# A change to a kernel

A Trainium2 kernel in raw Bass. Each change is traced through the code before it is run; then its result is given, and at the end why.

## The inputs

From the reference program:

~~~python
kernel_name = 'mk_macaron_d2_jaxref_r8_13ceb9'
~~~

The reference program's inputs, by name, type and shape:

~~~text
L0_attn_x: float32 [8, 256, 128]
L0_attn_w_qkv: float32 [384, 128]
L0_attn_b_qkv: float32 [384]
L0_attn_w_lepe: float32 [128, 1, 3]
L0_attn_b_lepe: float32 [128]
L0_ffn_router_w: float32 [64, 128]
L0_ffn_w_gate: float32 [64, 128, 96]
L0_ffn_w_up: float32 [64, 128, 96]
L0_ffn_w_down: float32 [64, 96, 128]
L0_ffn_ws_gate_up: float32 [128, 192]
L0_ffn_ws_down: float32 [96, 128]
L1_attn_Wq: float32 [128, 1024]
L1_attn_bq: float32 [1024]
L1_attn_Wk: float32 [128, 1024]
L1_attn_Wv: float32 [128, 1024]
L1_attn_Wproj: float32 [1024, 128]
L1_attn_bproj: float32 [128]
L1_attn_Wr: float32 [128, 160]
L1_attn_br: float32 [160]
L1_attn_b_nd: float32 [10, 128]
L1_ffn_Wg: float32 [128, 8]
L1_ffn_bg: float32 [8]
L1_ffn_W1: float32 [8, 128, 512]
L1_ffn_b1: float32 [8, 512]
L1_ffn_W2: float32 [8, 512, 128]
L1_ffn_b2: float32 [8, 128]
~~~

## The kernel

This version passes the check below. Parts that the changes do not touch are left out, as marked.

~~~python
from contextlib import ExitStack
import numpy as np
import concourse.bass as bass
from concourse import mybir
F32 = mybir.dt.float32
BF16 = mybir.dt.bfloat16
I32 = mybir.dt.int32
F32R = mybir.dt.float32r
ALU = mybir.AluOpType
ACT = mybir.ActivationFunctionType
AX = mybir.AxisListType
ds = bass.ds
P = 128
BATCH = 8
SEQ = 256
TOKENS = BATCH * SEQ
TILES = TOKENS // P
BLOCK = 512
EPS = 1e-5
E0, TOP0, F0, CAPACITY = 64, 8, 96, 64
E1, F1 = 8, 512
FC1 = F1 // P
class Chain:
    def __init__(self, sem, start=0):
        self.sem, self.n = sem, start
    def on(self, ins):
        self.n += 1
        ins.then_inc(self.sem, 1)
        return self.n
class Core:
    def __init__(self, nc, ctx):
        self.nc, self.ctx = nc, ctx
        self.stage_sems = []
        self.indirect_sems = [ctx.enter_context(nc.semaphore(f"indirect{i}")) for i in range(8)]
        self.indirect_counts = [0] * 8
    def sem(self, name):
        s = self.ctx.enter_context(self.nc.semaphore(name))
        self.stage_sems.append(s)
        return s
    def indirect(self, totals):
        own = [(self.indirect_sems[i], self.indirect_counts[i]) for i in range(len(totals))]
        for i, n in enumerate(totals):
            self.indirect_counts[i] += n
        return own
def wait_sent(eng, sent, n):
    sem, before = sent
    eng.wait_ge(sem, before + n)
def bcast(ap, n):
    return ap.unsqueeze(len(ap.shape)).to_broadcast(list(ap.shape) + [n])
def constants(core):
    nc, ctx = core.nc, core.ctx
    core.x = ctx.enter_context(nc.sbuf_tensor("x", [P, TILES, P], F32))
    core.ident = ctx.enter_context(nc.sbuf_tensor("ident", [P, P], F32))
    core.identb = ctx.enter_context(nc.sbuf_tensor("identb", [P, P], BF16))
    core.tri = ctx.enter_context(nc.sbuf_tensor("tri", [P, P], BF16))
    core.ones = ctx.enter_context(nc.sbuf_tensor("ones", [P, P], BF16))
    core.psum = ctx.enter_context(nc.psum_tensor("psum", [P, 8, 512], F32))
    core.bank = [core.psum[:, i, :] for i in range(8)]
    core.const_filled = core.sem("const_filled")
    core.const_ready = core.sem("const_ready")
    def pool(eng):
        eng.memset(core.ident[:, :], 0.0).then_inc(core.const_filled, 1)
        eng.memset(core.identb[:, :], 0.0).then_inc(core.const_filled, 1)
        eng.memset(core.tri[:, :], 1.0).then_inc(core.const_filled, 1)
        eng.memset(core.ones[:, :], 1.0).then_inc(core.const_ready, 1)
        eng.wait_ge(core.const_filled, 3)
        for m in (core.ident, core.identb):
            eng.affine_select(out=m[:, :], in_=m[:, :], compare_op=ALU.not_equal, fill=1.0,
                              base=0, pattern=[[-1, P]], channel_multiplier=1).then_inc(core.const_ready, 1)
        eng.affine_select(out=core.tri[:, :], in_=core.tri[:, :], compare_op=ALU.is_ge, fill=0.0,
                          base=0, pattern=[[1, P]], channel_multiplier=-1).then_inc(core.const_ready, 1)
    return pool
class LayerNorm:
    def __init__(self, core, ctx, name, xn=None):
        nc = core.nc
        self.core = core
        sb = lambda n, s, d=F32: ctx.enter_context(nc.sbuf_tensor(f"{name}_{n}", s, d))
        self.xn = sb("xn", [P, TILES, P]) if xn is None else xn
        self.xnT = sb("xnT", [P, TOKENS])
# ... lines 80 to 92 left out
    def vector(self, dve):
        c = Chain(self.chain)
        def step(ins):
            dve.wait_ge(c.sem, c.on(ins))
# ... lines 97 to 107 left out
        step(dve.tensor_tensor(t, rstd, rstd, ALU.mult))
        step(dve.tensor_tensor(t, t, ve, ALU.mult))
        step(dve.tensor_scalar(t, t, -0.5, 1.5, ALU.mult, ALU.add))
        step(dve.tensor_tensor(rstd, rstd, t, ALU.mult))
        for t in range(TILES):
            dve.tensor_scalar(self.xn[:, t, :], x[:, t, :], self.mean_var[:, t, 0:1], self.rstd[:, t:t + 1],
                              ALU.subtract, ALU.mult).then_inc(self.xn_ready, 1)
    def tensor(self, pe):
        for t in range(TILES):
            pe.wait_ge(self.xn_ready, t + 1)
            last = pe.transpose(self.ps[t // 4][:, P * (t % 4):P * (t % 4) + P], self.xn[:, t, :],
                                self.core.ident[:, :])
            if t % 4 == 3:
                last.then_inc(self.turned, 1)
    def scalar(self, act):
        act.wait_ge(self.var_ready, 1)
        act.activation(self.std[:, :], self.ve[:, :], ACT.Sqrt).then_inc(self.std_ready, 1)
        for q in range(4):
            act.wait_ge(self.turned, q + 1)
            act.activation(self.xnT[:, 512 * q:512 * q + 512], self.ps[q][:, :], ACT.Copy).then_inc(self.xnT_ready, 1)
# ... lines 128 to 133 left out
    pe.matmul(out, lhs[1], rhs[0], start=start, stop=False)
    pe.matmul(out, lhs[0], rhs[1], start=False, stop=False)
    return pe.matmul(out, lhs[0], rhs[0], start=False, stop=stop)
def mixture_one(core, name, ctx, w):
    nc = core.nc
# ... lines 139 to 151 stand in the diff
    rows = sb("rows", [P, K, TILES, ROW])
    ln = LayerNorm(core, ctx, name, xn=rows[:, 0, :, 0:P])
    empty = sb("empty", [P, ROW])
    wg = sb("wg", [P, E1])
    bg = sb("bg", [P, E1])
    logit = sb("logit", [P, TILES, 2 * E1])
    top = sb("top", [P, TILES, 8])
    repl = sb("repl", [P, TILES, 2 * E1])
    taken = sb("taken", [P, TILES, E1])
    sel = sb("sel", [P, TILES, E1], BF16)
    chosen = sb("chosen", [P, E1], BF16)
    chosen_f = sb("chosen_f", [P, E1])
    lower = sb("lower", [P, E1, E1])
    fill = sb("fill", [P, E1])
    cmp = sb("cmp", [P, E1, E1])
    tiles_of = sb("tiles_of", [P, E1])
# ... lines 168 to 177 stand in the diff
    lowp = sb("lowp", [P, TILES])
    slot = sb("slot", [P, K, TILES], I32)
    most = sb("most", [P, TILES])
    ex = sb("ex", [P, TILES, E1])
    total = sb("total", [P, TILES])
# ... lines 183 to 196 stand in the diff
    ps_logit = bank[7].rearrange("p (a n) -> p a n", a=4)
    ps_rank = bank[4][:, 0:P]
    ps_count = bank[5][:, 0:E1]
    sem = lambda n: core.sem(f"{name}_{n}")
# ... lines 201 to 204 left out
    lower_ready = sem("lower_ready")
# ... lines 206 to 211 left out
    chosen_ready = sem("chosen_ready")
    ranked = sem("ranked")
    counted = sem("counted")
    experts_ready = sem("experts_ready")
# ... lines 216 to 223 stand in the diff
    h_done = sem("h_done")
    relu_done = sem("relu_done")
    y_done = sem("y_done")
    y_ready = sem("y_ready")
    back_loaded = [sem(f"back_loaded{i}") for i in range(4)]
    def sync(sp):
        sp.dma_start(wg[:, :], w["Wg"]).then_inc(loaded, 16)
        sp.dma_start(bg[:, :], w["bg"].unsqueeze(0).to_broadcast([P, E1])).then_inc(loaded, 16)
        sp.wait_ge(empty_filled, 2)
# ... lines 233 to 259 stand in the diff
    def gpsimd(pool):
        pool.memset(empty[:, 0:P], 0.0).then_inc(empty_filled, 1)
        pool.iota(empty[:, P:ROW].bitcast(I32), [[0, ROW - P]], base=NOWHERE, channel_multiplier=0).then_inc(empty_filled, 1)
        pool.iota(rows[:, :, :, P:P + 1].rearrange("p k t n -> p k (t n)").bitcast(I32), [[1, K], [K, TILES]], base=0,
                  channel_multiplier=K * TILES).then_inc(numbered, 1)
        pool.memset(rows[:, :, :, P + 1:ROW], 0.0).then_inc(numbered, 1)
        pool.memset(logit[:, :, E1:2 * E1], ABSENT).then_inc(absent_filled, 1)
        pool.memset(lower[:, :, :], 1.0).then_inc(lower_filled, 1)
        pool.iota(fill[:, :], [[SLOTS, E1]], base=0, channel_multiplier=0,
# ... lines 269 to 274 stand in the diff
        pool.wait_ge(emptied, 16)
        pool.wait_ge(numbered, 2)
        pool.wait_ge(rows_doubled, 1)
        pool.wait_ge(slots_ready, 2)
        for k in range(K):
            for t in range(TILES):
                pool.indirect_dma_start(slots_dram[:, :], bass.IndirectOffsetOnAxis(ap=slot[:, k, t:t + 1], axis=0),
                                        rows[:, k, t, :], None, bounds_check=PASSES * SLOTS - 1,
# ... lines 283 to 293 stand in the diff
        for q in range(4):
            pe.wait_ge(ln.xnT_ready, q + 1)
            for i in range(4 * q, 4 * q + 4):
                last = pe.matmul(ps_logit[:, i // 4, E1 * (i % 4):E1 * (i % 4) + E1], ln.xnT[:, P * i:P * i + P],
                                 wg[:, :], start=True, stop=True)
# ... lines 299 to 304 stand in the diff
                             stop=(d == TILES - 1), skip_group_check=True)
# ... lines 306 to 334 stand in the diff
            if i + 1 < PASSES:
                turn(i + 1)
            hidden(i)
            if i >= 1:
                down(i - 1)
        down(PASSES - 1)
    def scalar(act):
        ln.scalar(act)
        act.wait_ge(ln.xn_ready, TILES)
# ... lines 344 to 357 stand in the diff
        def step(ins):
            dve.wait_ge(c_.sem, c_.on(ins))
        def over_tiles(ap):
            return ap.unsqueeze(1).to_broadcast([P, TILES, E1])
        dve.wait_ge(logits_done, 1)
        dve.wait_ge(absent_filled, 1)
        step(dve.tensor_tensor(logit[:, :, 0:E1].rearrange("p (a b) e -> p a b e", b=4),
                               ps_logit[:, :, 0:4 * E1].rearrange("p a (b e) -> p a b e", b=4),
                               bg[:, :].unsqueeze(1).unsqueeze(1).to_broadcast([P, 4, 4, E1]), ALU.add))
# ... lines 367 to 370 left out
        step(dve.memset(top[:, :, K:8], ABSENT))
        for t in range(TILES):
            last = dve.match_replace(repl[:, t, :], top[:, t, :], logit[:, t, :], TAKEN)
        step(last)
        dve.tensor_scalar(sel[:, :, :], repl[:, :, 0:E1], 1.0e38, None, ALU.is_gt).then_inc(sel_ready, 1)
        step(dve.tensor_scalar(taken[:, :, :], repl[:, :, 0:E1], 1.0e38, None, ALU.is_gt))
        step(dve.tensor_reduce(chosen_f[:, :], taken[:, :, :].rearrange("p t e -> p e t"), AX.X, ALU.add))
# ... lines 378 to 384 stand in the diff
        step(dve.tensor_tensor(cmp[:, :, :], lower[:, :, :], tiles_of[:, :].unsqueeze(1).to_broadcast([P, E1, E1]),
                               ALU.mult))
        step(dve.tensor_reduce(first_tile[:, :], cmp[:, :, :], AX.X, ALU.add))
        step(dve.tensor_scalar(offset[:, :], first_tile[:, :], float(SLOTS), None, ALU.mult))
        dve.wait_ge(ranked, 1)
        step(dve.tensor_tensor(place[:, :, :], ps_rank.rearrange("p (t e) -> p t e", e=E1), over_tiles(offset[:, :]),
                               ALU.add))
        step(dve.tensor_tensor(place[:, :, :], place[:, :, :], taken[:, :, :], ALU.mult))
        dve.tensor_reduce(both[:, :], place[:, :, :], AX.X, ALU.add)
        step(dve.tensor_reduce(high[:, :], place[:, :, :], AX.X, ALU.max))
        dve.tensor_scalar(slot[:, 1, :], high[:, :], -1.0, None, ALU.add).then_inc(slots_ready, 1)
        step(dve.tensor_tensor(lowp[:, :], both[:, :], high[:, :], ALU.subtract))
# ... lines 397 to 405 stand in the diff
        step(dve.tensor_reduce(den[:, :], ex[:, :, :], AX.X, ALU.add))
# ... lines 407 to 429 stand in the diff
                xT_out(i + 1)
# ... lines 431 to 436 stand in the diff
                for t in range(4 * q, 4 * q + 4):
                    last = dve.scalar_tensor_tensor(core.x[:, t, :], back[:, t, k, :], weight[:, k, t:t + 1],
                                                    core.x[:, t, :], ALU.mult, ALU.add)
                step(last)
    return dict(sync=sync, gpsimd=gpsimd, tensor=tensor, scalar=scalar, vector=vector)
def mixture_zero(core, name, ctx, w):
    nc = core.nc
    sb = lambda n, s, d=F32: ctx.enter_context(nc.sbuf_tensor(f"{name}_{n}", s, d))
    ln = LayerNorm(core, ctx, name)
    bank = core.bank
# ... lines 447 to 449 left out
    WSLOTS = 10
    QUADS = E0 // WE
    CE = BLOCK // CAPACITY
# ... lines 453 to 461 left out
    ex = sb("ex", [P, TILES, E0])
# ... lines 463 to 465 left out
    base = sb("base", [P, TILES, E0])
# ... lines 467 to 471 left out
    count = sb("count", [1, 1], I32)
    zeros = sb("zeros", [P, BLOCK], BF16)
# ... lines 474 to 477 left out
    S = sb("S", [P, RING, BLOCK], BF16)
# ... lines 479 to 481 left out
    act_s = sb("act_s", [F0, 2, BLOCK])
    hT = sb("hT", [F0, 2, BLOCK])
# ... lines 484 to 489 left out
    ST = sb("ST", [P, RING, BLOCK])
    summed = sb("summed", [P, P])
    sem = lambda n: core.sem(f"{name}_{n}")
# ... lines 493 to 501 left out
    weights_ready = sem("weights_ready")
# ... lines 503 to 514 left out
    w_loaded = [sem(f"w_loaded{i}") for i in range(WSLOTS)]
# ... lines 516 to 520 left out
    y_done = sem("y_done")
# ... lines 522 to 540 left out
    def sync(sp):
# ... lines 542 to 544 left out
        sp.dma_start(number[:, :], w["slot_number"].unsqueeze(0).to_broadcast([P, CAPACITY])).then_inc(loaded, 16)
        for q in range(QUADS):
            s = q % WSLOTS
            if q >= WSLOTS:
                sp.wait_ge(y_done, q - WSLOTS + 1)
            sp.dma_start(wgu[s][:, :, :], w["gate_up"][:, WE * q:WE * q + WE, :]).then_inc(w_loaded[s], 16)
            sp.dma_start(wd[s][:, :, :], w["down"][:, WE * q:WE * q + WE, :]).then_inc(w_loaded[s], 16)
    def gpsimd(pool):
        pool.memset(zeros[:, :], 0.0).then_inc(filled, 1)
        pool.memset(place[:, TILES, :], 0.0).then_inc(filled, 1)
        for i, (value, rest, parts) in enumerate(three_parts):
            for k, (full, out) in enumerate(((value, rest), (rest, parts[2]))):
                pool.wait_ge(rounded, 2 * i + (k + 1))
                pool.tensor_tensor(out, full, parts[k], ALU.subtract).then_inc(cut, 1)
# ... lines 559 to 562 left out
    def tensor(pe):
# ... lines 564 to 571 left out
        def shared(q):
            gate, up = bank[2 * (q % 2)], bank[2 * (q % 2) + 1]
            xq = ln.xnT[:, BLOCK * q:BLOCK * q + BLOCK]
            if q >= 2:
                pe.wait_ge(sh_added, q - 1)
            pe.matmul(gate[0:F0, :], wsgu[:, 0:F0], xq, start=True, stop=True)
            pe.matmul(up[0:F0, :], wsgu[:, F0:2 * F0], xq, start=True, stop=True).then_inc(sh_gu, 1)
        def shared_out(q):
            pe.wait_ge(sh_h, q + 1)
            for t in range(4):
                last = pe.matmul(bank[2 * (q % 2)][:, P * t:P * t + P], hT[:, q % 2, P * t:P * t + P], wsd[:, :],
# ... lines 583 to 590 left out
        for h in range(2):
            m = mask[:, 8 * h:8 * h + 8, :].rearrange("p t e -> p (t e)")
            pe.matmul(bank[4 + h], core.tri[:, :], m, start=True, stop=True)
            last = pe.matmul(bank[6 + h], core.ones[:, :], m, start=True, stop=True)
# ... lines 595 to 602 left out
        n = pe.value_load(count[0:1, 0:1], min_val=1, max_val=TILES)
# ... lines 604 to 606 left out
        for half in range(2):
# ... lines 608 to 612 left out
            with pe.Fori(0, n) as t:
                for k in range(HALF):
                    pe.wait_ge(s_made[half], t * HALF + (k + 1))
                    for i in range(3):
                        pe.matmul(bank[k], xpart[:, i, ds(t, 1), :].rearrange("p t n -> p (t n)"), S[:, k, :],
                                  start=False, stop=False, skip_group_check=True)
                    for j in range(WP):
                        p = (half * HALF + k) * WP + j
                        rhs = wpart[:, ds(t, 1), 2 * p:2 * p + 2, :].rearrange("p t e i -> p (t e i)")
# ... lines 622 to 628 left out
        def gate_up(q):
            s = q % WSLOTS
            pe.wait_ge(w_loaded[s], 32 * (q // WSLOTS + 1))
# ... lines 632 to 639 left out
        def turn_hidden(q):
# ... lines 641 to 643 left out
            for j in range(2):
                last = pe.transpose(turned_bank(q)[:, P * j:P * j + P], hidden[:, q % 2, j, :], core.ident[:, :])
            last.then_inc(h_turned, 1)
        def down(q):
# ... lines 648 to 657 left out
            last.then_inc(y_done, 1)
# ... lines 659 to 696 left out
    def scalar(act):
        def copy(out, in_):
            return act.activation(out, in_, ACT.Copy)
# ... lines 700 to 703 left out
        act.activation(ex[:, :, :], ex[:, :, :], ACT.Exp).then_inc(exp_done, 1)
# ... lines 705 to 709 left out
        for q in range(4):
# ... lines 711 to 714 left out
            if q == 1:
                round_part(0, 1)
                act.wait_ge(weights_ready, 1)
# ... lines 718 to 721 left out
        n = act.value_load(count[0:1, 0:1], min_val=1, max_val=TILES)
        for k in range(2 * HALF):
            act.wait_ge(gathered, k + 1)
            act.activation(XT[:, BLOCK * k:BLOCK * k + BLOCK], bank[k % HALF], ACT.Copy).then_inc(xt_ready, 1)
# ... lines 726 to 738 left out
        with act.Fori(0, n) as t:
            for k in range(CHUNKS):
                act.wait_ge(c_turned, t * CHUNKS + (k + RING + 1))
                act.wait_ge(combined, t * CHUNKS + (k + 1))
                copy(ST[:, k % RING, :].bitcast(F32R), bank[k % RING].bitcast(BF16)[:, 0:BLOCK]).then_inc(st_ready, 1)
    def vector(dve):
        ln.vector(dve)
        c = Chain(chain)
        def step(ins):
            dve.wait_ge(c.sem, c.on(ins))
        def shared_hidden(q):
# ... lines 750 to 752 left out
            dve.tensor_tensor(hT[:, q % 2, :], act_s[:, q % 2, :], bank[2 * (q % 2) + 1][0:F0, :],
                              ALU.mult).then_inc(sh_h, 1)
        def shared_add(q):
            dve.wait_ge(sh_y, q + 1)
            xq = core.x[:, 4 * q:4 * q + 4, :]
            dve.scalar_tensor_tensor(xq, bank[2 * (q % 2)].rearrange("p (t n) -> p t n", n=P), 0.5, xq,
                                     ALU.mult, ALU.add).then_inc(sh_added, 1)
        most, den = (col[:, i, :] for i in range(2))
        dve.wait_ge(logits_done, 1)
        for h in range(2):
            lg = bank[4 + h].rearrange("p (t e) -> p t e", e=E0)
            step(dve.tensor_reduce(most[:, 8 * h:8 * h + 8], lg, AX.X, ALU.max))
            step(dve.tensor_tensor(ex[:, 8 * h:8 * h + 8, :], lg, bcast(most[:, 8 * h:8 * h + 8], E0), ALU.subtract))
        dve.sem_inc(shifted, 1)
        dve.wait_ge(exp_done, 1)
        for i in range(TILES):
            last = dve.max(top[:, i, :], ex[:, i, :])
        step(last)
        shared_hidden(0)
        for i in range(TILES):
            last = dve.match_replace(repl[:, i, :], top[:, i, :], ex[:, i, :], -1.0)
# ... lines 774 to 778 left out
        step(dve.scalar_tensor_tensor(weight[:, :, :], repl[:, :, :], 0.0, ex[:, :, :], ALU.is_lt, ALU.mult))
        step(dve.tensor_reduce(den, top[:, :, :], AX.X, ALU.add))
        step(dve.reciprocal(den, den))
        step(dve.tensor_scalar(den, den, 0.5, None, ALU.mult))
        step(dve.tensor_tensor(weight[:, :, :], weight[:, :, :], bcast(den, E0), ALU.mult))
        dve.sem_inc(weights_ready, 1)
# ... lines 785 to 787 left out
        step(dve.memset(base[:, 0, :], 0.0))
        for i in range(TILES - 1):
            tot = bank[6 + i // 8][:, E0 * (i % 8):E0 * (i % 8) + E0]
            step(dve.tensor_tensor(base[:, i + 1, :], base[:, i, :], tot, ALU.add))
        step(dve.tensor_reduce(room[:, 0, :], base[0:1, :, :], AX.X, ALU.min))
        step(dve.tensor_scalar(room[:, 1, :], room[:, 0, :], float(CAPACITY), None, ALU.is_lt))
        step(dve.tensor_reduce(count_f[:, :], room[:, 1, :], AX.X, ALU.add))
# ... lines 795 to 797 left out
        for h in range(2):
            cum = bank[4 + h].rearrange("p (t e) -> p t e", e=E0)
            bh = base[:, 8 * h:8 * h + 8, :]
            step(dve.tensor_tensor(bh, bh, cum, ALU.add))
        step(dve.scalar_tensor_tensor(base[:, :, :], base[:, :, :], float(CAPACITY), base[:, :, :], ALU.is_le, ALU.mult))
        step(dve.tensor_tensor(place[:, 0:TILES, :], base[:, :, :], mask[:, :, :], ALU.mult))
# ... lines 804 to 806 left out
        n = dve.value_load(count[0:1, 0:1], min_val=1, max_val=TILES)
        def make_chunk(t, k, slot):
            return dve.tensor_tensor(S[:, slot, :].rearrange("p (t e n) -> p t e n", t=1, n=CAPACITY),
                                     bcast(place[:, ds(t, 1), CE * k:CE * k + CE], CAPACITY),
                                     number[:, :].unsqueeze(1).unsqueeze(1).to_broadcast([P, 1, CE, CAPACITY]),
                                     ALU.is_equal)
# ... lines 813 to 820 left out
        step(dve.tensor_reduce(wboth[:, :, :], bank[4][:, 0:6 * PAIRS].rearrange("p (q e i) -> p q e i", e=2, i=3),
                               AX.X, ALU.add))
# ... lines 823 to 827 left out
        def take_hidden(q):
# ... lines 829 to 831 left out
            dve.tensor_tensor(hidden[:, q % 2, :, :], gate[:, q % 2, :, :], gate_up_bank(q)[:, :, F0:2 * F0],
                              ALU.mult).then_inc(h_ready, 1)
        def take_turned(q):
            dve.wait_ge(h_turned, q + 1)
            if q >= 2:
                dve.wait_ge(y_done, q - 1)
            dve.tensor_copy(hiddenT[:, q % 2, :], turned_bank(q)).then_inc(hT_ready, 1)
        def take_outputs(g):
            dve.wait_ge(y_done, 2 * g + 2)
# ... lines 841 to 843 left out
            dve.tensor_tensor(ys_group(g), y_bank(g).rearrange("p (q n) -> p q n", n=P), bcast(wslot[:, p], P),
                              ALU.mult).then_inc(ys_ready, 1)
# ... lines 846 to 856 left out
        with dve.Fori(0, n) as t:
# ... lines 858 to 862 left out
            dve.tensor_reduce(summed[:, :], bank[6][:, 0:2 * P].rearrange("p (i n) -> p n i", i=2), AX.X,
                              ALU.add).then_inc(sum_read, 1)
            dve.wait_ge(sum_read, t + 2)
            xt = core.x[:, ds(t, 1), :].rearrange("p t n -> p (t n)")
# ... lines 867 to 872 left out
def attention_zero(core, name, ctx, w):
    nc = core.nc
    sb = lambda n, s, d=F32: ctx.enter_context(nc.sbuf_tensor(f"{name}_{n}", s, d))
    ln = LayerNorm(core, ctx, name)
    bank = core.bank
    SCALE = float(1.0 / np.sqrt(D0))
# ... lines 879 to 892 left out
    vT = sb("vT", [P, BLOCK])
    lT = sb("lT", [P, TOKENS])
# ... lines 895 to 941 left out
    def sync(sp):
        sp.dma_start(wqkv[:, :, :], w["w_qkv"]).then_inc(loaded, 16)
        sp.dma_start(bqkv[:, :, :], w["b_qkv"].unsqueeze(0).to_broadcast([P, 3, P])).then_inc(loaded, 16)
# ... lines 945 to 949 left out
    def gpsimd(pool):
# ... lines 951 to 959 left out
        pool.affine_select(out=select[:, :, :], in_=select[:, :, :], compare_op=ALU.not_equal, fill=1.0, base=0,
                           pattern=[[-1, H0], [0, P]], channel_multiplier=1).then_inc(filled, 1)
        pool.wait_ge(filled, 8)
        pool.affine_select(out=select[:, :, :], in_=select[:, :, :], compare_op=ALU.not_equal, fill=1.0, base=-H0,
                           pattern=[[-1, H0], [0, P]], channel_multiplier=1).then_inc(consts, 1)
# ... lines 965 to 980 left out
    def stack_batch(copy, b):
        s = b % 2
        t = slice(2 * b, 2 * b + 2)
        for a, copies in enumerate((
# ... lines 985 to 987 left out
            for i, slots in copies:
# ... lines 989 to 991 left out
                last = copy(dst, src.unsqueeze(2).to_broadcast([P, 2 * H0, n, D0]))
# ... lines 993 to 1002 left out
    def tensor(pe):
# ... lines 1004 to 1042 left out
        def turn_out(b, s, g, following=False):
# ... lines 1044 to 1049 left out
            for qt in range(2):
                last = pe.transpose(bank[7][:, P * qt:P * qt + P], OT[:, g % 2, P * qt:P * qt + P], core.ident[:, :])
            last.then_inc(o_turned, 1)
        def turn_convolution(b, s):
            pe.wait_ge(o_added, b * 4 + 1)
            pe.wait_ge(v_staged, b + 1)
            for qt in range(2):
                last = pe.transpose(bank[7][:, P * qt:P * qt + P], lTs[s][:, P * qt:P * qt + P], core.ident[:, :])
# ... lines 1058 to 1092 left out
        for q in range(4):
# ... lines 1094 to 1104 left out
            pe.matmul(bank[7], wqkv[:, 2, :], ln.xnT[:, BLOCK * q:BLOCK * q + BLOCK],
# ... lines 1106 to 1131 left out
    def scalar(act):
        def copy(out, in_):
            return act.activation(out, in_, ACT.Copy)
# ... lines 1135 to 1151 left out
        for q in range(4):
# ... lines 1153 to 1158 left out
            act.activation(part[0][:, :, 4 * q:4 * q + 4, :], z[:, :, :, :], ACT.Copy).then_inc(rounded, 1)
            act.wait_ge(rest_ready, 2 * q + 1)
            act.activation(part[1][:, :, 4 * q:4 * q + 4, :], rest[:, :, :, :], ACT.Copy).then_inc(rounded, 1)
# ... lines 1162 to 1173 left out
    def vector(dve):
        ln.vector(dve)
        c = Chain(chain)
        def step(ins):
            dve.wait_ge(c.sem, c.on(ins))
        dve.wait_ge(loaded, 7 * 16)
        for q in range(4):
# ... lines 1181 to 1183 left out
            for i in range(2):
                step(dve.tensor_tensor(z[:, i, :, :], bank[4 + i].rearrange("p (t n) -> p t n", n=P),
                                       bqkv[:, i, :].unsqueeze(1).to_broadcast([P, 4, P]), ALU.add))
# ... lines 1187 to 1242 left out
        def finish_group(b, s, g):
# ... lines 1244 to 1247 left out
            dve.tensor_tensor(attn[:, :, :, :], o[:, :, :, 0:D0], bcast(rden[:, :, :], D0), ALU.mult).then_inc(o_scaled, 1)
# ... lines 1249 to 1284 left out
RH = 8
ZW = 3 * SPAN
MASKED = 1e9
def attention_one(core, name, ctx, w):
    nc = core.nc
    sb = lambda n, s, d=F32: ctx.enter_context(nc.sbuf_tensor(f"{name}_{n}", s, d))
    ln = LayerNorm(core, ctx, name)
    bank = core.bank
    RSCALE = float(D1) ** -0.5
    GH = RH // 2
# ... lines 1295 to 1314 left out
    SLOTS = 4
# ... lines 1316 to 1324 left out
    flat = X1[0][:, :, :].rearrange("p h n -> p (h n)")
# ... lines 1326 to 1343 left out
    x_turned = [[core.sem(f"{name}_x_turned{i}{c}") for c in range(2)] for i in range(2)]
# ... lines 1345 to 1372 left out
    def sync(sp):
# ... lines 1374 to 1378 left out
        sp.dma_start(bp_row[:, :], w["bproj"].unsqueeze(0).to_broadcast([P, P])).then_inc(loaded, 16)
# ... lines 1380 to 1387 left out
        for s in range(2):
            for q in range(2):
                rows = z[s][q].ap().rearrange("(p h n) -> p h n", h=H1, n=ZW)
                for side in ((2 * SPAN,), (0, 2 * SPAN))[q]:
                    sp.dma_start(rows[:, :, side:side + SPAN],
                                 pad[:, :].unsqueeze(1).to_broadcast([P, H1, SPAN])).then_inc(pads_written, 16)
        for b in range(BATCH):
            s = b % 2
            for c in range(2):
# ... lines 1397 to 1408 left out
                for q in range(2):
                    turned = bass.AP(z[s][q], RH * c * ZW + 2 * SPAN - 1 - SPAN * q,
                                     [[H1 * ZW - 1, P], [ZW, RH], [1, SPAN * (q + 1)]])
                    sp.dma_start((X0, X1)[q][s][:, heads, :], turned).then_inc(x_turned[s][c], 16)
    def gpsimd(pool):
# ... lines 1414 to 1420 left out
        def split(b):
            if b >= 2:
                pool.wait_ge(piece_done, (b - 1) * PIECES)
            full, high, rest = ln.xnT[:, SEQ * b:SEQ * b + SEQ], xs[0][:, b % 2, :], xs[1][:, b % 2, :]
            high_part(pool.tensor_copy, high, full).then_inc(xs_high, 1)
            pool.wait_ge(xs_high, b + 1)
            rest_part(pool, rest, full, high).then_inc(xs_ready, 1)
# ... lines 1428 to 1435 left out
    def normalise(eng, b, h):
# ... lines 1437 to 1440 left out
        eng.tensor_scalar(pr[:, o, P:3 * P], pr[:, o, P:3 * P], rinv[:, o, 1:2], None, ALU.mult).then_inc(pn_ready, 1)
# ... lines 1442 to 1553 left out
    def store_piece(eng, is_act, b, kind):
# ... lines 1555 to 1564 left out
        elif which == "G":
# ... lines 1566 to 1568 left out
            first = RH * c + GH * half
# ... lines 1570 to 1584 left out
    def scalar(act):
# ... lines 1586 to 1588 left out
        for raw, parts in cuts:
            high_part(lambda out, in_: act.activation(out, in_, ACT.Copy), parts[0], raw).then_inc(w_high, 1)
        act.wait_ge(prep, 2)
        def probabilities(n):
            o = n % SLOTS
            act.wait_ge(l_ready, n + 1)
            if n >= SLOTS:
                act.wait_ge(p_turned, n - SLOTS + 1)
# ... lines 1597 to 1600 left out
        def take_turned(n):
# ... lines 1602 to 1604 left out
            act.activation(PT[:, n % TSLOTS, :], bank[2 + n % 2][:, 0:3 * P], ACT.Copy).then_inc(pT_ready, 1)
        def take_values(m):
# ... lines 1607 to 1610 left out
            act.activation(AT[:, c, :], bank[4 + 3 * (c % 2)][:, 0:SEQ], ACT.Copy).then_inc(aT_ready, 1)
# ... lines 1612 to 1625 left out
    def vector(dve):
        ln.vector(dve)
        dve.wait_ge(loaded, LOADS * 16)
        dve.tensor_scalar(bq[:, 1, :], bq[:, 0, :], -RSCALE, None, ALU.mult).then_inc(prep, 1)
# ... lines 1630 to 1633 left out
        dve.tensor_tensor(core.x[:, :, :], core.x[:, :, :],
                          bp_row[:, :].unsqueeze(1).to_broadcast([P, TILES, P]), ALU.add).then_inc(prep, 1)
        dve.wait_ge(prep, 2)
        def logits(b, h):
# ... lines 1638 to 1640 left out
            if n >= SLOTS:
                dve.wait_ge(p_ready, n - SLOTS + 1)
            if h % RH == 0:
                dve.wait_ge(x_turned[s][h // RH], 32 * (b // 2 + 1))
# ... lines 1645 to 1649 left out
        def invert(b, h):
            n = b * H1 + h
            dve.wait_ge(p_ready, n + 1)
            if POOL_NORMALISES and n >= SLOTS:
                dve.wait_ge(pn_ready, n - SLOTS + 1)
            dve.reciprocal(rinv[:, n % SLOTS, :], sums[:, n % SLOTS, :]).then_inc(inv_ready, 1)
# ... lines 1656 to 1677 left out
        core = Core(nc, ctx)
# ... lines 1679 to 1737 left out
    step = np.exp(np.arange(0, D0, 2, dtype=np.float32) * np.float32(-np.log(10000.0) / D0))
# ... lines 1739 to 1774 left out
~~~

## The check

Each version is built for the chip and then run in the instruction-level simulator with its race detector on. The run must end, and the outputs must be finite and agree with the reference within bounds. A version can fail by a data race, a semaphore race, a deadlock, NaN or inf, wrong values, a read of memory that it has not written, or a refusal by the build. The simulator fills memory that was never written with NaN and refuses most reads of bytes that still belong to an earlier tile.

## Change 1, to the kernel above

~~~diff
--- before.py
+++ after.py
@@ -139,13 +139,12 @@
     sb = lambda n, s, d=F32: ctx.enter_context(nc.sbuf_tensor(f"{name}_{n}", s, d))
     bank = core.bank
     K = 2
-    SLOTS = 256
-    HALVES = SLOTS // P
+    SLOTS = P
     PASSES = K * TOKENS // SLOTS + E1 - 1
     ROW = 132
-    WBUF = 6
-    YBUF = 4
-    GROUPS = ((0, 1), (1, 4), (4, 12), (12, PASSES))
+    YBUF = 6
+    GROUPS = ((0, 2), (2, 8), (8, 22), (22, PASSES))
+    WARM = 18
     ABSENT = -3.0e38
     TAKEN = 3.0e38
     NOWHERE = 1 << 20
@@ -168,10 +167,13 @@
     first_tile = sb("first_tile", [P, E1])
     end_tile = sb("end_tile", [P, E1])
     offset = sb("offset", [P, E1])
-    tile_number = sb("tile_number", [1, PASSES])
-    tile_cmp = sb("tile_cmp", [1, PASSES, E1])
-    tile_sum = sb("tile_sum", [1, PASSES])
+    tile_number = sb("tile_number", [P, PASSES])
+    expert_number = sb("expert_number", [P, E1])
+    tile_cmp = sb("tile_cmp", [P, PASSES, E1])
+    tile_pick = sb("tile_pick", [P, PASSES, E1])
+    tile_sum = sb("tile_sum", [P, PASSES])
     tile_expert = sb("tile_expert", [1, PASSES], I32)
+    tile_bias = sb("tile_bias", [P, FC1, PASSES])
     place = sb("place", [P, TILES, E1])
     both = sb("both", [P, TILES])
     high = sb("high", [P, TILES])
@@ -183,14 +185,15 @@
     den = sb("den", [P, TILES])
     part = sb("part", [P, TILES, E1])
     weight = sb("weight", [P, K, TILES])
-    w1 = [sb(f"w1_{i}", [P, F1]) for i in range(WBUF)]
-    w2 = [sb(f"w2_{i}", [P, FC1, P]) for i in range(WBUF)]
-    b1 = [sb(f"b1_{i}", [P, FC1]) for i in range(WBUF)]
-    b2 = [sb(f"b2_{i}", [P, P]) for i in range(WBUF)]
-    xin = sb("xin", [P, PASSES * HALVES, ROW])
+    w1 = sb("w1", [P, E1, F1])
+    w2 = sb("w2", [P, E1, FC1, P])
+    b1 = sb("b1", [P, E1, FC1])
+    b2 = sb("b2", [E1, P])
+    exT = sb("exT", [E1, TOKENS])
+    xin = sb("xin", [P, PASSES, ROW])
     xT = sb("xT", [P, 2, SLOTS])
     hT = sb("hT", [P, 2, FC1, SLOTS])
-    y = [sb(f"y{i}", [P, HALVES, P]) for i in range(YBUF)]
+    y = [sb(f"y{i}", [P, P]) for i in range(YBUF)]
     back = sb("back", [P, TILES, K, P])
     slots_dram = nc.dram_tensor(f"{name}_slots_dram", [PASSES * SLOTS, ROW], F32)
     back_dram = nc.dram_tensor(f"{name}_back_dram", [K * TOKENS, P], F32)
@@ -216,8 +219,14 @@
     slots_ready = sem("slots_ready")
     shifted = sem("shifted")
     exp_done = sem("exp_done")
-    rows_sent, *y_sent = core.indirect([16 * K * TILES] + [16 * HALVES * len(range(s, PASSES, YBUF)) for s in range(YBUF)])
-    w_loaded = [sem(f"w_loaded{i}") for i in range(WBUF)]
+    rows_sent, *y_sent = core.indirect([16 * K * TILES] + [16 * len(range(s, PASSES, YBUF)) for s in range(YBUF)])
+    w_loaded = sem("w_loaded")
+    weights_ready = sem("weights_ready")
+    ex_turned = sem("ex_turned")
+    exT_ready = sem("exT_ready")
+    b2_done = sem("b2_done")
+    b2_added = sem("b2_added")
+    bias_ready = sem("bias_ready")
     x_loaded = [sem(f"x_loaded{i}") for i in range(len(GROUPS))]
     x_turned = sem("x_turned")
     xT_ready = sem("xT_ready")
@@ -233,27 +242,17 @@
         per = PASSES * SLOTS // P
         sp.dma_start(slots_dram[:, :].rearrange("(p r) n -> p r n", p=P),
                      empty[:, :].unsqueeze(1).to_broadcast([P, per, ROW])).then_inc(emptied, 16)
-        sp.wait_ge(experts_ready, 1)
-        def weights(i):
-            s = i % WBUF
-            if i >= WBUF:
-                sp.wait_ge(y_ready, i - WBUF + 1)
-                sp.wait_ge(relu_done, FC1 * (i - WBUF + 1))
-            e = sp.value_load(tile_expert[0:1, i:i + 1], min_val=0, max_val=E1 - 1)
-            sp.dma_start(w1[s][:, :], w["W1"][ds(e, 1)].rearrange("a d f -> d (a f)")).then_inc(w_loaded[s], 16)
-            sp.dma_start(b1[s][:, :], w["b1"][:, ds(e, 1), :].rearrange("p a c -> p (a c)")).then_inc(w_loaded[s], 16)
-            sp.dma_start(w2[s][:, :, :], w["W2"][ds(e, 1)].rearrange("a (c p) d -> p (a c) d", p=P)).then_inc(w_loaded[s], 16)
-            sp.dma_start(b2[s][:, :], w["b2"][ds(e, 1), :].to_broadcast([P, P])).then_inc(w_loaded[s], 16)
-        for i in range(WBUF):
-            weights(i)
+        sp.dma_start(b1[:, :, :], w["b1"]).then_inc(w_loaded, 16)
+        sp.dma_start(b2[:, :], w["b2"]).then_inc(w_loaded, 16)
+        for e in range(E1):
+            sp.dma_start(w1[:, e, :], w["W1"][e]).then_inc(w_loaded, 16)
+            sp.dma_start(w2[:, e, :, :], w["W2"][e].rearrange("(c p) d -> p c d", p=P)).then_inc(w_loaded, 16)
         wait_sent(sp, rows_sent, 16 * K * TILES)
         for g, (first, end) in enumerate(GROUPS):
-            sp.dma_start(xin[:, HALVES * first:HALVES * end, :], slots_dram[SLOTS * first:SLOTS * end, :]
+            sp.dma_start(xin[:, first:end, :], slots_dram[SLOTS * first:SLOTS * end, :]
                          .rearrange("(a p) n -> p a n", p=P)).then_inc(x_loaded[g], 16)
-        for i in range(WBUF, PASSES):
-            weights(i)
         for s in range(YBUF):
-            wait_sent(sp, y_sent[s], 16 * HALVES * len(range(s, PASSES, YBUF)))
+            wait_sent(sp, y_sent[s], 16 * len(range(s, PASSES, YBUF)))
         rows_back = back_dram[:, :].rearrange("(p t k) d -> p t k d", p=P, k=K)
         for q in range(4):
             sp.dma_start(back[:, 4 * q:4 * q + 4, :, :], rows_back[:, 4 * q:4 * q + 4, :, :]).then_inc(back_loaded[q], 16)
@@ -269,6 +268,8 @@
                   allow_small_or_imprecise_dtypes=True).then_inc(lower_ready, 1)
         pool.iota(tile_number[:, :], [[1, PASSES]], base=0, channel_multiplier=0,
                   allow_small_or_imprecise_dtypes=True).then_inc(lower_ready, 1)
+        pool.iota(expert_number[:, :], [[1, E1]], base=0, channel_multiplier=0,
+                  allow_small_or_imprecise_dtypes=True).then_inc(lower_ready, 1)
         pool.wait_ge(lower_filled, 1)
         pool.affine_select(out=lower[:, :, :], in_=lower[:, :, :], compare_op=ALU.is_gt, fill=0.0,
                            base=0, pattern=[[1, E1], [-1, E1]], channel_multiplier=0).then_inc(lower_ready, 1)
@@ -283,11 +284,10 @@
                                         oob_is_err=False).then_inc(rows_sent[0], 16)
         for i in range(PASSES):
             pool.wait_ge(y_ready, i + 1)
-            for a in range(HALVES):
-                pool.indirect_dma_start(back_dram[:, :],
-                                        bass.IndirectOffsetOnAxis(ap=xin[:, HALVES * i + a, P:P + 1].bitcast(I32), axis=0),
-                                        y[i % YBUF][:, a, :], None, bounds_check=K * TOKENS - 1,
-                                        oob_is_err=False).then_inc(y_sent[i % YBUF][0], 16)
+            pool.indirect_dma_start(back_dram[:, :],
+                                    bass.IndirectOffsetOnAxis(ap=xin[:, i, P:P + 1].bitcast(I32), axis=0),
+                                    y[i % YBUF][:, :], None, bounds_check=K * TOKENS - 1,
+                                    oob_is_err=False).then_inc(y_sent[i % YBUF][0], 16)
     def tensor(pe):
         ln.tensor(pe)
         pe.wait_ge(loaded, 32)
@@ -299,6 +299,7 @@
         last.then_inc(logits_done, 1)
         pe.wait_ge(sel_ready, 1)
         flat = sel[:, :, :].rearrange("p t e -> p (t e)")
+        sel_flat = flat.unsqueeze(1).to_broadcast([P, 4, P])
         pe.matmul(ps_rank, core.tri[:, :], flat, start=True, stop=False, skip_group_check=True)
         for d in range(1, TILES):
             last = pe.matmul(ps_rank[:, E1 * d:P], core.ones[:, :], flat[:, 0:E1 * (TILES - d)], start=False,
@@ -306,29 +307,47 @@
         last.then_inc(ranked, 1)
         pe.wait_ge(chosen_ready, 1)
         pe.matmul(ps_count, core.ones[:, :], chosen[:, :], start=True, stop=True).then_inc(counted, 1)
+        pe.wait_ge(experts_ready, 1)
+        expert = [pe.value_load(tile_expert[0:1, i:i + 1], min_val=0, max_val=E1 - 1) for i in range(PASSES)]
+        pe.wait_ge(weights_ready, 1)
+        for t in range(TILES):
+            last = pe.transpose(bank[t // 4][0:E1, P * (t % 4):P * (t % 4) + P], ex[:, t, :], core.ident[:, :])
+            if t % 4 == 3:
+                last.then_inc(ex_turned, 1)
+        pe.wait_ge(w_loaded, 16 * (2 + 2 * E1))
+        for q in range(4):
+            pe.wait_ge(exT_ready, q + 1)
+            for t in range(4 * q, 4 * q + 4):
+                last = pe.matmul(bank[q][:, P * (t % 4):P * (t % 4) + P], exT[:, P * t:P * t + P], b2[:, :], start=True,
+                                 stop=True)
+            last.then_inc(b2_done, 1)
+        wait_sent(pe, rows_sent, 16 * (K * TILES - 4))
+        for i in range(WARM):
+            pe.matmul(bank[4], core.ones[:, :], sel_flat, start=True, stop=True)
         def turn(i):
             pe.wait_ge(x_loaded[next(g for g, (_, end) in enumerate(GROUPS) if i < end)], 16)
             if i >= 2:
                 pe.wait_ge(xT_ready, i - 1)
-            for a in range(HALVES):
-                last = pe.transpose(bank[6 + i % 2][:, P * a:P * a + P], xin[:, HALVES * i + a, 0:P], core.ident[:, :])
-            last.then_inc(x_turned, 1)
+            pe.transpose(bank[6 + i % 2][:, 0:P], xin[:, i, 0:P], core.ident[:, :]).then_inc(x_turned, 1)
         def hidden(i):
-            pe.wait_ge(w_loaded[i % WBUF], 64 * (i // WBUF + 1))
             pe.wait_ge(xT_ready, i + 1)
+            if i < 2:
+                pe.wait_ge(b2_added, i + 1)
+            else:
+                pe.wait_ge(relu_done, FC1 * (i - 1))
             for c in range(FC1):
-                if i >= 2:
-                    pe.wait_ge(relu_done, FC1 * (i - 2) + (c // 2 * 2 + 2))
-                pe.matmul(bank[2 * (i % 2) + c // 2][:, SLOTS * (c % 2):SLOTS * (c % 2) + SLOTS],
-                          w1[i % WBUF][:, P * c:P * c + P], xT[:, i % 2, :], start=True, stop=True).then_inc(h_done, 1)
+                last = pe.matmul(bank[i % 2][:, P * c:P * c + P],
+                                 w1[:, ds(expert[i], 1), P * c:P * c + P].rearrange("p a f -> p (a f)"), xT[:, i % 2, :],
+                                 start=True, stop=True)
+            last.then_inc(h_done, 1)
         def down(i):
             if i >= 2:
                 pe.wait_ge(y_ready, i - 1)
-            pe.wait_ge(relu_done, FC1 * (i + 1))
-            for a in range(HALVES):
-                for c in range(FC1):
-                    last = pe.matmul(bank[4 + i % 2][:, P * a:P * a + P], hT[:, i % 2, c, P * a:P * a + P],
-                                     w2[i % WBUF][:, c, :], start=(c == 0), stop=(c == FC1 - 1))
+            for c in range(FC1):
+                pe.wait_ge(relu_done, FC1 * i + c + 1)
+                last = pe.matmul(bank[4 + i % 2][:, 0:P], hT[:, i % 2, c, :],
+                                 w2[:, ds(expert[i], 1), c, :].rearrange("p a d -> p (a d)"),
+                                 start=(c == 0), stop=(c == FC1 - 1))
             last.then_inc(y_done, 1)
         turn(0)
         for i in range(PASSES):
@@ -344,14 +363,17 @@
         act.activation(rows[:, 1, :, 0:P], rows[:, 0, :, 0:P], ACT.Copy).then_inc(rows_doubled, 1)
         act.wait_ge(shifted, 1)
         act.activation(ex[:, :, :], ex[:, :, :], ACT.Exp).then_inc(exp_done, 1)
+        for q in range(4):
+            act.wait_ge(ex_turned, q + 1)
+            act.activation(exT[:, BLOCK * q:BLOCK * q + BLOCK], bank[q][0:E1, :], ACT.Copy).then_inc(exT_ready, 1)
+        act.wait_ge(bias_ready, 1)
         for i in range(PASSES):
-            act.wait_ge(w_loaded[i % WBUF], 64 * (i // WBUF + 1))
             if i >= 2:
                 act.wait_ge(y_done, i - 1)
+            act.wait_ge(h_done, i + 1)
             for c in range(FC1):
-                act.wait_ge(h_done, FC1 * i + (c // 2 * 2 + 2))
-                act.activation(hT[:, i % 2, c, :], bank[2 * (i % 2) + c // 2][:, SLOTS * (c % 2):SLOTS * (c % 2) + SLOTS],
-                               ACT.Relu, bias=b1[i % WBUF][:, c:c + 1]).then_inc(relu_done, 1)
+                act.activation(hT[:, i % 2, c, :], bank[i % 2][:, P * c:P * c + P], ACT.Relu,
+                               bias=tile_bias[:, c, i:i + 1]).then_inc(relu_done, 1)
     def vector(dve):
         ln.vector(dve)
         c_ = Chain(chain)
@@ -378,7 +400,7 @@
         dve.tensor_copy(chosen[:, :], chosen_f[:, :]).then_inc(chosen_ready, 1)
         dve.tensor_tensor(ex[:, :, :], logit[:, :, 0:E1], bcast(most[:, :], E1), ALU.subtract).then_inc(shifted, 1)
         dve.wait_ge(counted, 1)
-        dve.wait_ge(lower_ready, 3)
+        dve.wait_ge(lower_ready, 4)
         step(dve.tensor_tensor(cmp[:, :, :], bcast(ps_count, E1), fill[:, :].unsqueeze(1).to_broadcast([P, E1, E1]),
                                ALU.is_gt))
         step(dve.tensor_reduce(tiles_of[:, :], cmp[:, :, :], AX.X, ALU.add))
@@ -397,9 +419,10 @@
         dve.tensor_scalar(slot[:, 0, :], lowp[:, :], -1.0, None, ALU.add).then_inc(slots_ready, 1)
         step(dve.tensor_tensor(end_tile[:, :], first_tile[:, :], tiles_of[:, :], ALU.add))
         step(dve.tensor_tensor(tile_cmp[:, :, :], bcast(tile_number[:, :], E1),
-                               end_tile[0:1, :].unsqueeze(1).to_broadcast([1, PASSES, E1]), ALU.is_ge))
+                               end_tile[:, :].unsqueeze(1).to_broadcast([P, PASSES, E1]), ALU.is_ge))
         step(dve.tensor_reduce(tile_sum[:, :], tile_cmp[:, :, :], AX.X, ALU.add))
-        dve.tensor_scalar(tile_expert[:, :], tile_sum[:, :], float(E1 - 1), None, ALU.min).then_inc(experts_ready, 1)
+        step(dve.tensor_scalar(tile_sum[:, :], tile_sum[:, :], float(E1 - 1), None, ALU.min))
+        dve.tensor_copy(tile_expert[:, :], tile_sum[0:1, :]).then_inc(experts_ready, 1)
         dve.wait_ge(exp_done, 1)
         step(dve.tensor_reduce(total[:, :], ex[:, :, :], AX.X, ALU.add))
         step(dve.tensor_tensor(ex[:, :, :], ex[:, :, :], taken[:, :, :], ALU.mult))
@@ -407,23 +430,36 @@
         step(dve.scalar_tensor_tensor(den[:, :], total[:, :], 1e-9, den[:, :], ALU.mult, ALU.add))
         step(dve.reciprocal(den[:, :], den[:, :]))
         step(dve.tensor_scalar(den[:, :], den[:, :], 0.5, None, ALU.mult))
-        step(dve.tensor_tensor(ex[:, :, :], ex[:, :, :], bcast(den[:, :], E1), ALU.mult))
+        dve.tensor_tensor(ex[:, :, :], ex[:, :, :], bcast(den[:, :], E1), ALU.mult).then_inc(weights_ready, 1)
+        dve.wait_ge(weights_ready, 1)
         for k, where in ((1, high), (0, lowp)):
             step(dve.tensor_tensor(part[:, :, :], place[:, :, :], bcast(where[:, :], E1), ALU.is_equal))
             step(dve.tensor_tensor(part[:, :, :], part[:, :, :], ex[:, :, :], ALU.mult))
             step(dve.tensor_reduce(weight[:, k, :], part[:, :, :], AX.X, ALU.add))
+        step(dve.tensor_tensor(tile_cmp[:, :, :], bcast(tile_sum[:, :], E1),
+                               expert_number[:, :].unsqueeze(1).to_broadcast([P, PASSES, E1]), ALU.is_equal))
+        dve.wait_ge(w_loaded, 16 * (2 + 2 * E1))
+        for c in range(FC1):
+            step(dve.tensor_tensor(tile_pick[:, :, :], tile_cmp[:, :, :],
+                                   b1[:, :, c].unsqueeze(1).to_broadcast([P, PASSES, E1]), ALU.mult))
+            ins = dve.tensor_reduce(tile_bias[:, c, :], tile_pick[:, :, :], AX.X, ALU.add)
+            if c < FC1 - 1:
+                step(ins)
+        ins.then_inc(bias_ready, 1)
+        for q in range(4):
+            dve.wait_ge(b2_done, q + 1)
+            xq = core.x[:, 4 * q:4 * q + 4, :]
+            dve.tensor_tensor(xq, xq, bank[q].rearrange("p (t d) -> p t d", d=P), ALU.add).then_inc(b2_added, 1)
         def xT_out(i):
             dve.wait_ge(x_turned, i + 1)
             if i >= 2:
-                dve.wait_ge(h_done, FC1 * (i - 1))
+                dve.wait_ge(h_done, i - 1)
             dve.tensor_copy(xT[:, i % 2, :], bank[6 + i % 2][:, 0:SLOTS]).then_inc(xT_ready, 1)
         def y_out(i):
             dve.wait_ge(y_done, i + 1)
-            dve.wait_ge(w_loaded[i % WBUF], 64 * (i // WBUF + 1))
             if i >= YBUF:
-                wait_sent(dve, y_sent[i % YBUF], 16 * HALVES * (i // YBUF))
-            dve.tensor_tensor(y[i % YBUF][:, :, :], bank[4 + i % 2][:, 0:SLOTS].rearrange("p (a d) -> p a d", d=P),
-                              b2[i % WBUF][:, :].unsqueeze(1).to_broadcast([P, HALVES, P]), ALU.add).then_inc(y_ready, 1)
+                wait_sent(dve, y_sent[i % YBUF], 16 * (i // YBUF))
+            dve.tensor_copy(y[i % YBUF][:, :], bank[4 + i % 2][:, 0:P]).then_inc(y_ready, 1)
         xT_out(0)
         for i in range(PASSES):
             if i + 1 < PASSES:
@@ -431,6 +467,7 @@
             if i >= 1:
                 y_out(i - 1)
         y_out(PASSES - 1)
+        dve.wait_ge(b2_added, 4)
         for q in range(4):
             dve.wait_ge(back_loaded[q], 16)
             for k in range(K):
~~~

### Trace

1. Hunks in order.
- Constants: `SLOTS` 256→128, `HALVES` and `WBUF` removed, `YBUF` 4→6, new `GROUPS`, `WARM = 18`. `PASSES` = 2·2048/128+7 = 39.
- Tiles: `tile_number`, `tile_cmp` and `tile_sum` go to P partitions. New: `expert_number`, `tile_pick`, `tile_bias`, `exT`. `w1`, `w2`, `b1`, `b2` hold all experts. `xin`, `xT`, `hT`, `y` are resized.
- Semaphores: one `w_loaded`; new `weights_ready`, `ex_turned`, `exT_ready`, `b2_done`, `b2_added`, `bias_ready`; `y_sent` has six entries.
- SP: static weight loads, no `value_load`.
- Pool: one more iota on `lower_ready`; one send per pass.
- PE: 39 `value_load`s, `ex` transposes and b2 matmuls in banks 0–3, a wait on `rows_sent`, 18 warm matmuls in bank 4, hidden in banks 0/1, down in 4/5, turn in 6/7.
- ACT: `exT` copies, relus with `tile_bias`.
- DVE: `lower_ready` 4, expert and bias picks, `x` plus the b2 term, `y_out` as a copy, a final `b2_added` wait.

2. Counts and space. `core.indirect` gets 1+6 = 7 totals of 8 semaphores. Old weights, `xin`, `xT`, `hT` and `y` take 66,368 bytes per partition. The new ones with `exT` take 70,384. The picks add under 4 KiB. Growth is small, so no sum is needed. `GROUPS` covers 0..39 without a gap.

3. Do slots still fit? `fill` is iota `[[SLOTS, E1]]`: 0, 128, …, 896. `tiles_of` therefore counts at most 8 tiles, 1024 rows, where the old form reached 2048. An expert with more than 1024 of the 2048 tokens would overrun its tiles into the next expert's. The mean is 512, so this depends on the drawn inputs. It is a loss of generality, not a shown failure.

4. Weight loads. `w_loaded` gets 2 + 2·8 = 18 DMAs, 288. PE and DVE both wait `16 * (2 + 2 * E1)` = 288, the full total. PE reads `b2`, `w1` and `w2` after it and DVE reads `b1` after it. Closed.

5. Bias term. `tile_sum` is clamped with `step`, copied to `tile_expert`, then compared with `expert_number`. That tile is written before `lower_ready` reaches 4: fill, tile numbers, expert numbers, select. The old total of 3 plus one agrees. Each `tile_pick` is reduced under `step` before the next c overwrites it. The last reduce raises `bias_ready`, which ACT waits for. `ex` after masking and `den` holds the same weights that `part` picks, so `ex @ b2` equals the weighted b2 sum. Closed.

6. Banks 0–3. PE has waited `ln.xnT_ready` up to 4 before the logits, so the LayerNorm copies have ended before the `ex` transposes. ACT copies bank q after `ex_turned` q+1. The b2 matmuls overwrite it after `exT_ready` q+1. DVE adds after `b2_done` q+1. `hidden(0)` waits `b2_added` 1 and `hidden(1)` waits 2. `hidden(2)` waits `relu_done` 4, every relu of pass 0 on bank 0; `hidden(38)` waits 148, every relu through pass 36. Closed.

7. Pass pipeline.
- At i=2 DVE `xT_out(2)` waits `h_done` 1. ACT waits `y_done` 1 before it rewrites `hT[:, 0]`. `down(2)` waits `y_ready` 1.
- `down(i)` waits `FC1*i + c + 1`, raised by in-order ACT.
- At i=6 `y_out` waits `y_sent[0]` 16. The second send of that slot needs `y_ready` 7, which follows this wait, so only one increment can meet it.
- At i=38 it waits `16*6` on slot 2, after six sends. No cycle appears: PE issues turn, hidden, down; DVE issues `xT_out`, `y_out`.

8. `wait_sent(pe, rows_sent, 16 * (K * TILES - 4))`. Pool issues 32 indirect DMAs, each `.then_inc(rows_sent[0], 16)`, with no wait among them. PE waits for 28·16 = 448 of 512. Which increments can meet it? All 32 may be in flight together. The Trainium skill, DMA: Bandwidth & Descriptors, says nothing orders DMAs across the 16 engines. It also says that with several DMAs in flight on one semaphore a partial count can be filled by a later DMA's early engine completions. So 448 can be made up by many sets of partial increments, and no fixed 28 DMAs are named by it.

9. Is the memory harmed? The warm matmuls read `ones` and `sel` and write bank 4. `ps_rank` there is read by DVE before `slots_ready`, and every row DMA is issued after `slots_ready` 2. Any increment therefore implies that read has ended, and no data is wrong. The wait itself still fits the description of one that different increments can meet. SP's own wait on this semaphore takes the full 512. The other DMA waits printed in the changed code either take a full total or wait before the next send can be issued.

10. Warm operands. `sel_flat` is `[P, 4, P]`, 512 columns in bf16, against `bank[4]` `[P, 512]`: the counts agree at one bank. `down(0)` later writes bank 4 from the same engine with `start=True`. Whether the builder accepts the differing rank is not shown.

11. Registers. `expert = [pe.value_load(...) for i in range(PASSES)]` keeps 39 values live on PE, where SP formerly made 23. The Trainium skill does not say how many an engine has, so this stays a risk only.

12. End of stage. SP waits all `y_sent` totals: 7 sends for slots 0–2 and 6 for slots 3–5, 39 in all. `back` loads follow. DVE waits `b2_added` 4 before it reads and writes `core.x` again. Closed.

13. Weighing. Values, banks and pass waits close. The tile cap and the live registers are possible but unproved. The partial wait on `rows_sent` stands on every schedule: 32 unordered DMA completions raise one semaphore and PE waits for 28 of them. If the detector orders completions of one Pool queue, the version would pass. The forecast is a semaphore race at that wait.

Verdict before the run: it fails with a semaphore race (chance of passing: 42 in 100).

### Result

The version was refused by the build.

~~~text
AssertionError: a register-held lhsT / LDWEIGHTS address is not supported with float32 operands
  line 1752, in build: @block.tensor
  line 1756, in _: st["tensor"](pe)
  line 356, in tensor: hidden(i)
  line 339, in hidden: last = pe.matmul(bank[i % 2][:, P * c:P * c + P],
~~~

## Trying a fix

The message refuses a float32 `lhsT` whose address is in a register, at line 339, the matmul in `hidden`. `w1` is F32 and the change indexes it there with `ds(expert[i], 1)`, a value from `tile_expert`. Formerly SP put the register in a DMA and PE read a static `w1[i % WBUF]`. The repair must supply a static float32 `lhsT` while the weights stay resident. DVE can copy the chosen 512 columns before it copies `xT`: its existing wait, `h_done` i - 1, also frees the weights of pass i - 2, and `xT_ready` announces both. In `down` the register is in the moving `w2`; its `hT` is static, so it stays. Step 8's fault is separate: 448 of `rows_sent` can be reached by different increments, so that wait takes all 512.

~~~diff
--- before.py
+++ after.py
@@ -187,4 +187,5 @@
     weight = sb("weight", [P, K, TILES])
     w1 = sb("w1", [P, E1, F1])
+    w1_pass = sb("w1_pass", [P, 2, F1])
     w2 = sb("w2", [P, E1, FC1, P])
     b1 = sb("b1", [P, E1, FC1])
@@ -322,5 +323,5 @@
                                  stop=True)
             last.then_inc(b2_done, 1)
-        wait_sent(pe, rows_sent, 16 * (K * TILES - 4))
+        wait_sent(pe, rows_sent, 16 * K * TILES)
         for i in range(WARM):
             pe.matmul(bank[4], core.ones[:, :], sel_flat, start=True, stop=True)
@@ -338,5 +339,5 @@
             for c in range(FC1):
                 last = pe.matmul(bank[i % 2][:, P * c:P * c + P],
-                                 w1[:, ds(expert[i], 1), P * c:P * c + P].rearrange("p a f -> p (a f)"), xT[:, i % 2, :],
+                                 w1_pass[:, i % 2, P * c:P * c + P], xT[:, i % 2, :],
                                  start=True, stop=True)
             last.then_inc(h_done, 1)
@@ -451,8 +452,11 @@
             xq = core.x[:, 4 * q:4 * q + 4, :]
             dve.tensor_tensor(xq, xq, bank[q].rearrange("p (t d) -> p t d", d=P), ALU.add).then_inc(b2_added, 1)
+        dve.wait_ge(experts_ready, 1)
         def xT_out(i):
             dve.wait_ge(x_turned, i + 1)
             if i >= 2:
                 dve.wait_ge(h_done, i - 1)
+            e = dve.value_load(tile_expert[0:1, i:i + 1], min_val=0, max_val=E1 - 1)
+            step(dve.tensor_copy(w1_pass[:, i % 2, :], w1[:, ds(e, 1), :].rearrange("p a f -> p (a f)")))
             dve.tensor_copy(xT[:, i % 2, :], bank[6 + i % 2][:, 0:SLOTS]).then_inc(xT_ready, 1)
         def y_out(i):
~~~

Every `lhsT` in the pass loop is now static. `step` ends the weight copy before `xT_ready` rises, and `w_loaded` 288 precedes it. The new tile adds 4,096 bytes per partition and no semaphore. The full `rows_sent` wait needs nothing that PE issues after it. Left open are the register-held float32 `w2` as moving operand, 39 live values on PE with 39 more loads on DVE, and the cap of 1,024 rows per expert. A pass is more likely than not. Chance of passing: 69 in 100.

The patched version failed with a data race.

~~~text
RaceCondition: Single-core race (core 0)
WRITE(f1_slots_dram) without proper synchronization with prior op WRITE(f1_slots_dram) that updates indirect0 to 16, but this WRITE only waited on indirect0 >= 0. Both are SDMA packets (numbered per (queue, engine) ring, over the whole run, in the order their producers registered them): prior is packet #0 on SWDGE queue 0 (qPoolDynamic) engine 1; current is packet #15 on SWDGE queue 0 (qPoolDynamic) engine 14: different SDMA engines of one queue, and nothing but a waited semaphore orders packets across engines. Remedy: wait the earlier DMA's semaphore before issuing the later one, or keep ever [cut]
[cut]
~~~

### A second try, on top of the first

The build's refusal is gone and a second fault shows. Two row scatters write overlapping `f1_slots_dram` bytes: the prior write is packet #0 on engine 1 and updates `indirect0` to 16; the current one, packet #15 on engine 14, waited only for 0. The message is cut. Before the change the 32 scatters passed with no wait between them, their slots being distinct. With `SLOTS` 256, the eight thresholds of `fill` allowed 8 * 256 = 2048 rows; with 128 they allow 1024, as step 3 recounts. An expert above that likely runs into the next expert's slots through `first_tile` and `offset`. Waits would only order lost rows. The repair compares against `TOKENS // SLOTS` = 16 thresholds, enough for every token; `PASSES` = 39 already covers 32 tiles and seven partial ones.

~~~diff
--- before.py
+++ after.py
@@ -162,5 +162,6 @@
     chosen_f = sb("chosen_f", [P, E1])
     lower = sb("lower", [P, E1, E1])
-    fill = sb("fill", [P, E1])
+    fill = sb("fill", [P, TOKENS // SLOTS])
+    fill_cmp = sb("fill_cmp", [P, E1, TOKENS // SLOTS])
     cmp = sb("cmp", [P, E1, E1])
     tiles_of = sb("tiles_of", [P, E1])
@@ -266,5 +267,5 @@
         pool.memset(logit[:, :, E1:2 * E1], ABSENT).then_inc(absent_filled, 1)
         pool.memset(lower[:, :, :], 1.0).then_inc(lower_filled, 1)
-        pool.iota(fill[:, :], [[SLOTS, E1]], base=0, channel_multiplier=0,
+        pool.iota(fill[:, :], [[SLOTS, TOKENS // SLOTS]], base=0, channel_multiplier=0,
                   allow_small_or_imprecise_dtypes=True).then_inc(lower_ready, 1)
         pool.iota(tile_number[:, :], [[1, PASSES]], base=0, channel_multiplier=0,
@@ -403,7 +404,7 @@
         dve.wait_ge(counted, 1)
         dve.wait_ge(lower_ready, 4)
-        step(dve.tensor_tensor(cmp[:, :, :], bcast(ps_count, E1), fill[:, :].unsqueeze(1).to_broadcast([P, E1, E1]),
-                               ALU.is_gt))
-        step(dve.tensor_reduce(tiles_of[:, :], cmp[:, :, :], AX.X, ALU.add))
+        step(dve.tensor_tensor(fill_cmp[:, :, :], bcast(ps_count, TOKENS // SLOTS),
+                               fill[:, :].unsqueeze(1).to_broadcast([P, E1, TOKENS // SLOTS]), ALU.is_gt))
+        step(dve.tensor_reduce(tiles_of[:, :], fill_cmp[:, :, :], AX.X, ALU.add))
         step(dve.tensor_tensor(cmp[:, :, :], lower[:, :, :], tiles_of[:, :].unsqueeze(1).to_broadcast([P, E1, E1]),
                                ALU.mult))
~~~

With 16 thresholds `tiles_of` is the rounded-up count for up to 2048 rows, so experts get disjoint ranges, every slot is written once, and the unordered scatters touch different rows. The two tiles grow by 544 bytes per partition; no semaphore count changes. The build now gets through, so registers and the dynamic `w2` operand are accepted. Left open are the passes after the scatters, which the stopped run may not have reached. Chance of passing: 83 in 100.

The patched version passed the check.

The patched version passed in the simulator; it was not run on a chip. The patch cures both faults for the check, and the last run bears out the 16 thresholds, which alone separate it from the racing version. "Every slot is written once" above is too strong: the scatters write each slot at most once, 4,096 rows into 4,992 slots, after the DMA from `empty` has filled them all. The full 512 on PE was not tested alone; it gives up starting the warm matmuls before the last four row DMAs end. The weight copies now stand in DVE's queue ahead of each `xT` copy. The register-held `w2` as moving operand is accepted.

## Why change 1 failed

The rule for `hidden` comes from the build's own message and bears on the stationary operand alone. `w1` takes the float32 default of `sb`, `d=F32`.

The runs showed a second rule. Scatters in flight together must write distinct rows, because nothing orders packets across engines. The kernel keeps them distinct by giving each expert a range of whole tiles, so the number of thresholds times `SLOTS` must reach the largest count an expert can have, `TOKENS`. Before the change `E1 * SLOTS` was exactly 2048, so the list of `E1` thresholds was long enough only through the size of `SLOTS`. The change halved `SLOTS` and left the list as it was. The run agrees with an expert above 1024 rows in the drawn inputs, though no count is printed.

On a chip. The build refuses this version, so no program exists and nothing reaches a chip.

The trace in hindsight. Step 4's count is right, but the trace missed the first fault there. It named `w1` and `w2` as PE reads and closed on the load count of 288, without asking whether a float32 stationary operand may sit at a register address. Step 11 quoted the `expert` list and asked only how many registers are live; the passing run keeps those 39 values on PE. The printed code showed the conflict: `d=F32` in `sb` and `ds(expert[i], 1)` in the lhsT position. The exact prohibition is known only from the message.

Step 3 found the second fault and recounted it rightly, then set it aside as a loss of generality. It did not carry the overrun on to the unordered scatters, where two writes to one slot are a race. Step 13's "Values, banks and pass waits close" is therefore false of the values.

Step 13's sentence that the version would pass if the detector ordered completions of one Pool queue is false: the build refuses it either way. The forecast semaphore race, drawn from step 8, was never tested, since the build stopped first and the patched version waits for the full total. Step 8's count, 448 of 512 on one semaphore, is right, and so are the byte sums of step 2.

To carry over. When a change moves a runtime index from a DMA source into a matmul, check which operand it addresses and that operand's dtype: this build refuses a register-held lhsT address with float32 operands. When a change shrinks a tile size, recount every threshold list whose length times that size must cover all tokens: a shortfall can turn distinct scatter rows into overlapping ones.
